# A change to a kernel

A Trainium2 kernel in Tile for eight cores. Each change is traced through the code before it is run; then its result is given, and at the end why.

## The kernel

This version passes the check below.

~~~python
from concourse import mybir, bass
from concourse.masks import make_identity
BF = mybir.dt.bfloat16
F32 = mybir.dt.float32
ALU = mybir.AluOpType
ACTF = mybir.ActivationFunctionType
AX = mybir.AxisListType
ENG = mybir.EngineType
HOLD = 12
EARLY = 28
HEAD = {29: (0, 0, 0), 30: (0, 1, 0), 31: (0, 0, 1), 32: (0, 1, 1)}
CORES = ("core_a", "core_b", "hbm")
def input_shard_spec():
    return {"adj": (CORES, None), "x": (CORES, None)}
def kernel(tc, ins, outs):
    nc = tc.nc
    with tc.sbuf_pool(name="sb", bufs=1) as sb, tc.sbuf_pool(name="wk", bufs=2) as wk, tc.psum_pool(
        name="ps", bufs=1
    ) as ps:
        ex = lambda n: [sb.tile([128, 8, 64], BF, name=f"{n}{t}") for t in range(5)]
        bufs = [ex(n) for n in ("zr", "zv", "va", "vb", "vc", "every")]
        shared = [r[:] for rr in bufs for r in rr]
        with tc.collective(replica_groups=[list(range(8))], shared_outs=shared, sems=30) as cc:
            with tc.manual_schedule(engines={ENG.PE, ENG.Activation, ENG.DVE, ENG.SP, ENG.Pool}):
                body(tc, nc, ins, outs[0], sb, wk, ps, cc, bufs)
def body(tc, nc, ins, out, sb, wk, ps, cc, bufs):
    zr, zv, va, vb, vc, every = bufs
    vecs = [zv, va, vb, vc]
    adj = ins["adj"]
    def obank(b):
        return ps.tile([128, 512], F32, name=f"o{b}", tag=f"o{b}", bufs=1)
    def sbank(k):
        return ps.tile([128, 512], F32, name=f"s{k}", tag=f"s{k}", bufs=1)
    turn = [0]
    def small():
        turn[0] += 1
        return sbank(turn[0] % 3)
    mm = nc.tensor.matmul
    V, S, P = nc.vector, nc.scalar, nc.gpsimd
    DR = sb.tile([64, 128], BF, name="DR")
    XO = sb.tile([128, 5, 64], BF, name="XO")
    Wst = sb.tile([128, 64], BF, name="Wst")
    par = sb.tile([128, 2], BF, name="par")
    A = sb.tile([128, 5, 5120], BF, name="A")
    av = adj[:, :].rearrange("(t i) c -> i t c", t=5)
    ld = nc.sync.dma_start
    def ldA(g0, g1, t0=0, t1=5):
        return ld(out=A[:, t0:t1, 128 * g0 : 128 * g1], in_=av[:, t0:t1, 128 * g0 : 128 * g1])
    ldA(0, 2)
    ld(out=DR[0:16, :], in_=ins["L0_gnn_diag_u"][:].rearrange("(g i) -> g i", i=128))
    ld(out=DR[16:40, :], in_=ins["L0_gnn_diag_i"][:].rearrange("(g i) -> g i", i=128))
    ld(out=XO[:], in_=ins["x"][:, :].rearrange("(t i) f -> i t f", t=5))
    ldA(2, 4)
    ldA(4, 6)
    ld(out=par[0:64, :], in_=ins["L0_gnn_par_u"][:].unsqueeze(0).broadcast_to([64, 2]))
    ld(out=par[64:128, :], in_=ins["L0_gnn_par_i"][:].unsqueeze(0).broadcast_to([64, 2]))
    for a, b in ((6, 8), (8, 10), (10, 14), (14, 18)):
        ldA(a, b)
    late = lambda **k: P.dma_start(**k)
    ident = sb.tile([128, 128], BF, name="ident")
    make_identity(nc, ident[:])
    late(out=Wst[0:64, :], in_=ins["L0_gnn_W_u"][:, :])
    late(out=Wst[64:128, :], in_=ins["L0_gnn_W_i"][:, :])
    WK = sb.tile([128, 4, 64], BF, name="WK")
    gam = sb.tile([128, 64], BF, name="gam")
    bet = sb.tile([128, 64], BF, name="bet")
    bia = sb.tile([128, 64], BF, name="bia")
    late(out=WK[0:64], in_=ins["L1_gnn_weight"][:, :, :].rearrange("k i o -> i k o"))
    late(out=WK[64:128], in_=ins["L1_gnn_weight"][:, :, :].rearrange("k i o -> i k o"))
    late(out=gam[:], in_=ins["L0_gnn_ln_gamma"][:].unsqueeze(0).broadcast_to([128, 64]))
    late(out=bet[:], in_=ins["L0_gnn_ln_beta"][:].unsqueeze(0).broadcast_to([128, 64]))
    late(out=bia[64:65, :], in_=ins["L1_gnn_bias"][:].unsqueeze(0))
    XB = sb.tile([128, 5, 64], F32, name="XB")
    RM = sb.tile([128, 3, 64], F32, name="RM")
    RC = sb.tile([128, 3, 64], BF, name="RC")
    w3m = sb.tile([128, 64], F32, name="w3m")
    rs = sb.tile([128, 3], F32, name="rs")
    X1T1 = sb.tile([128, 5, 128], BF, name="X1T1")
    T2P = sb.tile([128, 5, 128], BF, name="T2P")
    lo, hi = slice(0, 64), slice(64, 128)
    P.memset(RM[:], 0.0)
    P.memset(T2P[:], 0.0)
    P.memset(T2P[:, :, 64:65], 1.0)
    eps = sb.tile([128, 1], F32, name="eps")
    warm = sb.tile([128, 1], F32, name="warm")
    DU = sb.tile([128, 40], BF, name="DU")
    DI = sb.tile([128, 40], BF, name="DI")
    zero = sb.tile([128, 128], BF, name="zero")
    V.memset(zero[:], 0.0)
    heat = obank(4)
    for _ in range(22):
        mm(heat[:, 0:128], lhsT=zero[:], rhs=zero[:], start=True, stop=True)
    V.memset(eps[:], 1e-5)
    eps2 = sb.tile([128, 1], F32, name="eps2")
    V.memset(eps2[:], 1e-5 / 4096)
    V.memset(DU[:], 0.0)
    V.memset(DI[:], 0.0)
    S.activation(out=warm[:], in_=eps[:], func=ACTF.Sqrt, bias=eps[:], scale=1.0)
    pid = V.partition_id()
    AT = sb.tile([128, 40, 640], BF, name="AT")
    tev = [None] * 40
    def do_T(g):
        if g < EARLY:
            bank = obank(g % 5)
        else:
            k = (g - EARLY) % 5
            bank = obank(k + 2) if k < 3 else sbank(k - 2)
        ptb = bank[:].bitcast(BF)
        for t in range(5):
            nc.tensor.transpose(ptb[:, 128 * t : 128 * t + 128], A[:, t, 128 * g : 128 * g + 128], ident[:])
        tev[g] = (S.copy if g % 2 == 0 else V.tensor_copy)(out=AT[:, g, :], in_=ptb[:, 0:640])
    dps = small()
    nc.tensor.transpose(dps[:].bitcast(BF)[:, 0:40], DR[0:40, :], ident[0:40, 0:40])
    V.tensor_copy(out=DU[:, 0:16], in_=dps[:].bitcast(BF)[:, 0:16])
    V.tensor_copy(out=DI[:, 16:40], in_=dps[:].bitcast(BF)[:, 16:40])
    do_T(0)
    xps = small()[:].bitcast(BF)
    XOT = sb.tile([64, 5, 128], BF, name="XOT")
    for t in range(5):
        nc.tensor.transpose(xps[0:64, 128 * t : 128 * t + 128], XO[:, t, :], ident[:])
    S.copy(out=XOT[:], in_=xps[0:64, 0:640].rearrange("a (t b) -> a t b", t=5))
    XS = sb.tile([128, 5, 128], BF, name="XS")
    for j, D in enumerate((DU, DI)):
        V.tensor_tensor(
            out=XS[:, :, 64 * j : 64 * j + 64],
            in0=XO[:],
            in1=D[:, bass.ds(pid * 5, 5)].unsqueeze(2).broadcast_to([128, 5, 64]),
            op=ALU.mult,
        )
    Cm = sb.tile([64, 64], BF, name="Cm")
    V.tensor_scalar(out=Cm[:], in0=ident[0:64, 0:64], scalar1=1.0 / 64, scalar2=None, op0=ALU.subtract)
    do_T(1)
    xps2 = small()[:].bitcast(BF)
    XST = sb.tile([128, 5, 128], BF, name="XST")
    for t in range(5):
        nc.tensor.transpose(xps2[:, 128 * t : 128 * t + 128], XS[:, t, :], ident[:])
    V.tensor_copy(out=XST[:], in_=xps2[:, 0:640].rearrange("a (t b) -> a t b", t=5))
    wsum = sb.tile([128, 1], F32, name="wsum")
    wmean = sb.tile([128, 1], F32, name="wmean")
    p01 = sb.tile([128, 1], F32, name="p01")
    Wsc = sb.tile([128, 64], BF, name="Wsc")
    V.reduce_sum(out=wsum[:], in_=Wst[:], axis=AX.X)
    V.tensor_scalar(out=wmean[:], in0=wsum[:], scalar1=1.0 / 64, scalar2=None, op0=ALU.mult)
    V.tensor_tensor(out=p01[:], in0=par[:, 0:1], in1=par[:, 1:2], op=ALU.mult)
    V.tensor_scalar(
        out=Wsc[:], in0=Wst[:], scalar1=wmean[:], scalar2=p01[:], op0=ALU.subtract, op1=ALU.mult
    )
    for n in range(2, 6):
        do_T(n)
    EO = sb.tile([128, 5, 64], BF, name="EO")
    epsum = small()
    for t in range(5):
        mm(epsum[:, 64 * t : 64 * t + 64], lhsT=XOT[:, t, :], rhs=Cm[:], start=t == 0, stop=False, skip_group_check=True)
    for t in range(5):
        mm(epsum[:, 64 * t : 64 * t + 64], lhsT=XST[:, t, :], rhs=Wsc[:], start=False, stop=True, skip_group_check=True)
    V.tensor_copy(out=EO[:], in_=epsum[:, 0:320].rearrange("a (t f) -> a t f", t=5))
    zbank = [None] * 5
    ZS = sb.tile([128, 5, 8, 64], BF, name="ZS")
    ZM = sb.tile([128, 5, 64], BF, name="ZM")
    def do_Z(g):
        j, q = divmod(g, 8)
        if q == 0:
            zbank[j] = sbank(2 - j if j < 2 else (2 if j == 3 else 0))
        for t in range(5):
            mm(
                zbank[j][:, 64 * q : 64 * q + 64],
                lhsT=A[:, t, 128 * g : 128 * g + 128],
                rhs=EO[:, t, :],
                start=q == 0 and t == 0,
                stop=t == 4,
                skip_group_check=True,
            )
        if q == 7:
            S.copy(out=ZS[:, j], in_=zbank[j][:].rearrange("a (p f) -> a p f", p=8))
            inc = cc.remote_dma_broadcast_einops(
                zr[j][:], ZS[:, j], remote_sem=cc.sems[j], rearrange="R P S F -> S P R F"
            )
            cc.wait_inc(cc.sems[j], inc, acquire=[zr[j][:]])
    def share(k, t, src):
        sem = cc.sems[5 + 5 * k + t]
        inc = cc.remote_dma_broadcast_einops(vecs[k][t][:], src, remote_sem=sem, repeat="R P F -> S P R F")
        cc.wait_inc(sem, inc, acquire=[vecs[k][t][:]])
    def zsum(j):
        with nc.allow_low_precision(reason="sum of eight in f32, rounded once"):
            V.reduce_sum(out=ZM[:, j, :], in_=zr[j][:].rearrange("a q f -> a f q"), axis=AX.X)
        share(0, j, ZM[:, j, :])
    def params1():
        P.tensor_tensor(out=RM[lo, 0, :], in0=WK[lo, 0, :], in1=WK[lo, 2, :], op=ALU.subtract)
        P.tensor_scalar(out=w3m[hi], in0=WK[hi, 3, :], scalar1=-3.0, scalar2=None, op0=ALU.mult)
        P.tensor_tensor(out=RM[hi, 0, :], in0=WK[hi, 1, :], in1=w3m[hi], op=ALU.add)
        P.tensor_scalar(out=RM[lo, 1, :], in0=WK[lo, 3, :], scalar1=4.0, scalar2=None, op0=ALU.mult)
        P.tensor_scalar(out=RM[lo, 2, :], in0=WK[lo, 2, :], scalar1=2.0, scalar2=None, op0=ALU.mult)
        P.tensor_copy(out=RM[64:65, 2, :], in_=bia[64:65, :])
    XC = sb.tile([128, 5, 64], F32, name="XC")
    xs = sb.tile([128, 5], F32, name="xs")
    def params2():
        V.scalar_tensor_tensor(
            out=XB[:],
            in0=XO[:],
            scalar=2.0,
            in1=bet[:].unsqueeze(1).broadcast_to([128, 5, 64]),
            op0=ALU.mult,
            op1=ALU.add,
        )
        V.reduce_sum(out=xs[:], in_=XB[:], axis=AX.X)
        V.reduce_sum(out=rs[:], in_=RM[:], axis=AX.X)
        for dst, src, sm, n in ((XC, XB, xs, 5), (RC, RM, rs, 3)):
            V.scalar_tensor_tensor(
                out=dst[:],
                in0=sm[:].unsqueeze(2).broadcast_to([128, n, 64]),
                scalar=-1.0 / 64,
                in1=src[:],
                op0=ALU.mult,
                op1=ALU.add,
            )
    banks = [[None] * 5 for _ in range(4)]
    st = {}
    def unit(k, b, c):
        ent = banks[k][b]
        if ent is None:
            ent = banks[k][b] = [obank(b), True]
        for q in range(8):
            g = 8 * c + q if k == 0 else 5 * q + c
            mm(
                ent[0][:, 0:64],
                lhsT=AT[:, g, 128 * b : 128 * b + 128],
                rhs=vecs[k][c][:, q, :],
                start=ent[1],
                stop=True,
                skip_group_check=True,
            )
            ent[1] = False
    zn = 0
    for n in range(6, 40):
        do_T(n)
        lead = min(6, max(0, (n - 8) // 4))
        while n >= 8 and zn <= min(39, (n + lead) | 1):
            do_Z(zn)
            zn += 1
        if n == 19:
            params1()
        if n == 28:
            params2()
        g = n + HOLD
        if 18 <= g < 40 and g % 2 == 0:
            d = ldA(g, g + 2)
            if g < 34:
                tc.add_manual_dep(
                    d.ins,
                    tev[n].ins.name,
                    mybir.DependencyInfo(mybir.DependencyClass.Sync, mybir.DependencyReason.DATA),
                    reason="keep the queue short for the exchanges",
                )
        for j, m in enumerate((17, 20, 27, 33)):
            if n == m:
                zsum(j)
        if n == 36:
            zsum(4)
        if n in HEAD:
            unit(*HEAD[n])
    RAB, R3, R2 = (RC[:, k, :] for k in range(3))
    ev = []
    at = lambda time, fn: ev.append((time, len(ev), fn))
    aux = []
    def product(k, now, arrive, on_done):
        left = [set(range(5)) - {c for x, y, c in HEAD.values() if (x, y) == (k, b)} for b in range(5)]
        done = [None] * 5
        while any(left):
            while aux and aux[0][0] <= now:
                _, d, fn = aux.pop(0)
                at(now, fn)
                now += d
            for b in range(5):
                cs = [c for c in sorted(left[b], key=lambda c: arrive[c]) if arrive[c] <= now]
                if cs:
                    at(now, lambda b=b, c=cs[0]: unit(k, b, c))
                    left[b].remove(cs[0])
                    now += 0.265
                    if not left[b]:
                        done[b] = now
                        on_done(b, now)
                    break
            else:
                now = min([arrive[c] for b in range(5) for c in left[b]] + [a[0] for a in aux])
        return now, done
    def pe_task(time, dur, fn):
        aux.append((time, dur, fn))
        aux.sort(key=lambda a: a[0])
    def meansq(src, key):
        junk = wk.tile([128, 64], F32, name="junk", bufs=2)
        sd = wk.tile([128, 1], F32, name="sd", bufs=8)
        st["i", key] = S.activation(out=junk[:], in_=src, func=ACTF.Square, scale=0.125, accum_out=sd[:])
        st[key] = sd
    def root(key, scale=1.0, bias=eps):
        sd = st[key]
        st["r", key] = S.activation(out=sd[:], in_=sd[:], func=ACTF.Sqrt, bias=bias[:], scale=scale)
    def recip(key):
        V.reciprocal(out=st[key][:], in_=st[key][:])
    def lnA(t):
        hg = st["hg", t] = wk.tile([128, 64], F32, name="hg", bufs=3)
        mh = st["mh", t] = wk.tile([128, 1], F32, name="mh", bufs=3)
        V.scalar_tensor_tensor(
            out=hg[:],
            in0=banks[0][t][0][:, 0:64],
            scalar=1.0 / 64,
            in1=gam[:],
            op0=ALU.mult,
            op1=ALU.mult,
            accum_out=mh[:],
        )
    def lnB(t):
        y = st["y", t] = wk.tile([128, 64], F32, name="y", bufs=3)
        nm = st["nm", t] = wk.tile([128, 1], F32, name="nm", bufs=3)
        sd = st["A", t]
        V.scalar_tensor_tensor(
            out=y[:], in0=st["hg", t][:], scalar=sd[:], in1=XC[:, t, :], op0=ALU.mult, op1=ALU.add
        )
        V.tensor_scalar(
            out=nm[:], in0=st["mh", t][:], scalar1=sd[:], scalar2=-1.0 / 64, op0=ALU.mult, op1=ALU.mult
        )
    def lnS(t):
        junk = wk.tile([128, 64], F32, name="junk", bufs=2)
        sd = st["B", t] = wk.tile([128, 1], F32, name="sd", bufs=8)
        S.activation(
            out=junk[:], in_=st["y", t][:], func=ACTF.Square, bias=st["nm", t][:], scale=1.0, accum_out=sd[:]
        )
    T3 = sb.tile([128, 5, 64], BF, name="T3")
    X1, T1, T2 = X1T1[:, :, 0:64], X1T1[:, :, 64:128], T2P[:, :, 0:64]
    XT = sb.tile([128, 5, 128], BF, name="XT")
    V2T = sb.tile([128, 5, 128], BF, name="V2T")
    def lnC(t):
        V.tensor_scalar(
            out=X1[:, t, :],
            in0=st["y", t][:],
            scalar1=st["nm", t][:],
            scalar2=st["B", t][:],
            op0=ALU.add,
            op1=ALU.mult,
        )
        share(1, t, X1[:, t, :])
    def transp(src, dst, ts):
        pt = small()[:].bitcast(BF)
        n = len(ts)
        for k, t in enumerate(ts):
            nc.tensor.transpose(pt[:, 128 * k : 128 * k + 128], src[:, t, :], ident[:])
        S.copy(out=dst[:, ts[0] : ts[0] + n, :], in_=pt[:, 0 : 128 * n].rearrange("a (t b) -> a t b", t=n))
    def evac(k, t, dst):
        V.tensor_copy(out=dst[:, t, :], in_=banks[k][t][0][:, 0:64])
    arr = [[None] * 5 for _ in range(4)]
    last = [-9.0]
    def x1_done(t, now):
        c0 = last[0] = max(now + 0.1, last[0] + 1.30)
        at(c0, lambda: meansq(banks[0][t][0][:, 0:64], ("A", t)))
        at(c0 + 0.20, lambda: lnA(t))
        at(c0 + 0.20, lambda: root(("A", t), 1.0 / 4096, eps2))
        at(c0 + 0.55, lambda: recip(("A", t)))
        at(c0 + 0.75, lambda: lnB(t))
        at(c0 + 1.10, lambda: lnS(t))
        at(c0 + 1.30, lambda: root(("B", t), 1.0 / 64))
        at(c0 + 1.62, lambda: recip(("B", t)))
        at(c0 + 1.82, lambda: lnC(t))
        arr[1][t] = c0 + 3.2
    end, done = product(0, 0.0, [0, 0, 0, 0, 0.5], x1_done)
    def t1_done(t, now):
        at(now + 0.1, lambda: (evac(1, t, T1), share(2, t, T1[:, t, :])))
        arr[2][t] = now + 1.8
    end, done = product(1, end, arr[1], t1_done)
    def w3(t):
        h = small()
        mm(h[:, 0:64], lhsT=V2T[:, t, :], rhs=R3, start=True, stop=True)
        V.tensor_copy(out=T3[:, t, :], in_=h[:, 0:64])
        share(3, t, T3[:, t, :])
    def t2_done(t, now):
        at(now + 0.1, lambda: evac(2, t, T2))
        pe_task(now + 0.5, 0.07, lambda: transp(T2P, V2T, [t]))
        pe_task(now + 1.25, 0.04, lambda: w3(t))
        arr[3][t] = now + 2.8
    pe_task(arr[2][4] + 0.1, 0.33, lambda: transp(X1T1, XT, range(5)))
    end, done = product(2, end, arr[2], t2_done)
    def rest(t):
        if banks[3][t] is None:
            banks[3][t] = [obank(t), True]
        b = banks[3][t]
        for l, r in (
            (ident[:], X1[:, t, :]),
            (XT[:, t, :], RAB),
            (V2T[:, t, :], R2),
        ):
            mm(b[0][:, 0:64], lhsT=l, rhs=r, start=b[1], stop=True, skip_group_check=True)
            b[1] = False
    mine = [sb.tile([128, 64], BF, name=f"mine{t}") for t in range(5)]
    ov = out[:, :].rearrange("(p t i) f -> i p t f", p=8, i=128, t=5)
    def fin3(t):
        sd = st["F", t]
        recip(("F", t))
        st["fin", t] = V.tensor_scalar(
            out=mine[t][:], in0=banks[3][t][0][:, 0:64], scalar1=sd[:], scalar2=None, op0=ALU.mult
        )
        sem = cc.sems[25 + t]
        inc = cc.remote_dma_broadcast_einops(every[t][:], mine[t][:], remote_sem=sem, repeat="R P F -> S P R F")
        cc.wait_inc(sem, inc, acquire=[every[t][:]])
    lastf = [-9.0]
    def t3_done(t, now):
        now = lastf[0] = max(now, lastf[0] + 0.45)
        at(now + 0.10, lambda: meansq(banks[3][t][0][:, 0:64], ("F", t)))
        at(now + 0.45, lambda: root(("F", t)))
        at(now + 0.80, lambda: fin3(t))
    for t in range(5):
        pe_task(done[4] + 2.0 + 0.01 * t, 0.1, lambda t=t: rest(t))
    end, done = product(3, end, arr[3], t3_done)
    assert not aux
    for _, _, fn in sorted(ev, key=lambda e: e[:2]):
        fn()
    for t in range(5):
        d = nc.sync.dma_start(out=ov[:, :, t, :], in_=every[t][:])
        if t in (1, 2):
            first = st["fin", 3] if t == 1 else st["r", ("F", 4)]
            tc.add_manual_dep(
                d.ins,
                first.ins.name,
                mybir.DependencyInfo(mybir.DependencyClass.Sync, mybir.DependencyReason.DATA),
                reason="a send goes before this store",
            )
~~~

## The check

Each version is built for the chip and then run in the instruction-level simulator with its race detector on. The run must end, and the outputs must be finite and agree with the reference within bounds. A version can fail by a data race, a semaphore race, a deadlock, NaN or inf, wrong values, a read of memory that it has not written, or a refusal by the build. The simulator fills memory that was never written with NaN and refuses most reads of bytes that still belong to an earlier tile. Tile gives a tile its slot at its first write; tiles of one tag take their slots in the order in which the code first writes them, while other ready work may be reordered; a deadlock over slots is found when the kernel is built. The race detector takes semaphore waits and drains, with what follows from them, as order. Queue order serves between TensorE's matmuls and transposes, except in the row-tile case below; on another engine it does not order a compute instruction's write after an earlier compute instruction's read, whatever the distance. It also counts as data races, when nothing orders them, two engines on one PSUM bank and 32-partition quadrant, reads included; two matmuls from different row tiles of one tiling mode into one bank and quadrant; and two Pool instructions in which different Q7 cores both read or both write the same 16 partitions, the cores being counted from each operand's start partition. A wait on an engine's compute instruction covers its earlier compute instructions. Most reads of SBUF or PSUM bytes last written under another tensor's name are refused, padding included.

## Change 1, to the kernel above

~~~diff
--- before.py
+++ after.py
@@ -8,7 +8,7 @@
 ENG = mybir.EngineType
 HOLD = 12
 EARLY = 28
-HEAD = {29: (0, 0, 0), 30: (0, 1, 0), 31: (0, 0, 1), 32: (0, 1, 1)}
+HEAD = {}
 CORES = ("core_a", "core_b", "hbm")
 def input_shard_spec():
     return {"adj": (CORES, None), "x": (CORES, None)}
@@ -65,11 +65,12 @@
     gam = sb.tile([128, 64], BF, name="gam")
     bet = sb.tile([128, 64], BF, name="bet")
     bia = sb.tile([128, 64], BF, name="bia")
-    late(out=WK[0:64], in_=ins["L1_gnn_weight"][:, :, :].rearrange("k i o -> i k o"))
-    late(out=WK[64:128], in_=ins["L1_gnn_weight"][:, :, :].rearrange("k i o -> i k o"))
-    late(out=gam[:], in_=ins["L0_gnn_ln_gamma"][:].unsqueeze(0).broadcast_to([128, 64]))
-    late(out=bet[:], in_=ins["L0_gnn_ln_beta"][:].unsqueeze(0).broadcast_to([128, 64]))
-    late(out=bia[64:65, :], in_=ins["L1_gnn_bias"][:].unsqueeze(0))
+    def late_loads():
+        nc.sync.dma_start(out=WK[0:64], in_=ins["L1_gnn_weight"][:, :, :].rearrange("k i o -> i k o"))
+        nc.sync.dma_start(out=WK[64:128], in_=ins["L1_gnn_weight"][:, :, :].rearrange("k i o -> i k o"))
+        nc.sync.dma_start(out=gam[:], in_=ins["L0_gnn_ln_gamma"][:].unsqueeze(0).broadcast_to([128, 64]))
+        nc.sync.dma_start(out=bet[:], in_=ins["L0_gnn_ln_beta"][:].unsqueeze(0).broadcast_to([128, 64]))
+        nc.sync.dma_start(out=bia[64:65, :], in_=ins["L1_gnn_bias"][:].unsqueeze(0))
     XB = sb.tile([128, 5, 64], F32, name="XB")
     RM = sb.tile([128, 3, 64], F32, name="RM")
     RC = sb.tile([128, 3, 64], BF, name="RC")
@@ -203,16 +204,19 @@
             op1=ALU.add,
         )
         V.reduce_sum(out=xs[:], in_=XB[:], axis=AX.X)
+        center(XC, XB, xs, 5)
+    def params3():
         V.reduce_sum(out=rs[:], in_=RM[:], axis=AX.X)
-        for dst, src, sm, n in ((XC, XB, xs, 5), (RC, RM, rs, 3)):
-            V.scalar_tensor_tensor(
-                out=dst[:],
-                in0=sm[:].unsqueeze(2).broadcast_to([128, n, 64]),
-                scalar=-1.0 / 64,
-                in1=src[:],
-                op0=ALU.mult,
-                op1=ALU.add,
-            )
+        center(RC, RM, rs, 3)
+    def center(dst, src, sm, n):
+        V.scalar_tensor_tensor(
+            out=dst[:],
+            in0=sm[:].unsqueeze(2).broadcast_to([128, n, 64]),
+            scalar=-1.0 / 64,
+            in1=src[:],
+            op0=ALU.mult,
+            op1=ALU.add,
+        )
     banks = [[None] * 5 for _ in range(4)]
     st = {}
     def unit(k, b, c):
@@ -233,14 +237,14 @@
     zn = 0
     for n in range(6, 40):
         do_T(n)
-        lead = min(6, max(0, (n - 8) // 4))
+        lead = 2 if n >= 37 else 0
         while n >= 8 and zn <= min(39, (n + lead) | 1):
             do_Z(zn)
             zn += 1
-        if n == 19:
+        if n == 28:
+            late_loads()
+        if n == 39:
             params1()
-        if n == 28:
-            params2()
         g = n + HOLD
         if 18 <= g < 40 and g % 2 == 0:
             d = ldA(g, g + 2)
@@ -254,7 +258,7 @@
         for j, m in enumerate((17, 20, 27, 33)):
             if n == m:
                 zsum(j)
-        if n == 36:
+        if n == 39:
             zsum(4)
         if n in HEAD:
             unit(*HEAD[n])
@@ -346,21 +350,43 @@
         S.copy(out=dst[:, ts[0] : ts[0] + n, :], in_=pt[:, 0 : 128 * n].rearrange("a (t b) -> a t b", t=n))
     def evac(k, t, dst):
         V.tensor_copy(out=dst[:, t, :], in_=banks[k][t][0][:, 0:64])
+    at(0.3, params2)
+    at(9.0, params3)
     arr = [[None] * 5 for _ in range(4)]
-    last = [-9.0]
-    def x1_done(t, now):
-        c0 = last[0] = max(now + 0.1, last[0] + 1.30)
-        at(c0, lambda: meansq(banks[0][t][0][:, 0:64], ("A", t)))
-        at(c0 + 0.20, lambda: lnA(t))
-        at(c0 + 0.20, lambda: root(("A", t), 1.0 / 4096, eps2))
-        at(c0 + 0.55, lambda: recip(("A", t)))
-        at(c0 + 0.75, lambda: lnB(t))
-        at(c0 + 1.10, lambda: lnS(t))
-        at(c0 + 1.30, lambda: root(("B", t), 1.0 / 64))
-        at(c0 + 1.62, lambda: recip(("B", t)))
-        at(c0 + 1.82, lambda: lnC(t))
-        arr[1][t] = c0 + 3.2
-    end, done = product(0, 0.0, [0, 0, 0, 0, 0.5], x1_done)
+    def list_schedule(chains):
+        free = {"A": 0.0, "V": 0.0}
+        at_op = [0] * len(chains)
+        ready = [c[0] for c in chains]
+        while True:
+            best = None
+            for i, (_, ops) in enumerate(chains):
+                if at_op[i] < len(ops):
+                    e, d, lag, fn = ops[at_op[i]]
+                    key = (max(free[e], ready[i]), i)
+                    if best is None or key < best[0]:
+                        best = (key, i)
+            if best is None:
+                return ready
+            (s, i), _ = best
+            e, d, lag, fn = chains[i][1][at_op[i]]
+            at(s, fn)
+            free[e] = s + d
+            ready[i] = s + d + lag
+            at_op[i] += 1
+    def x1_chain(t):
+        return [
+            ("A", 0.20, 0.0, lambda: meansq(banks[0][t][0][:, 0:64], ("A", t))),
+            ("A", 0.19, 0.0, lambda: root(("A", t), 1.0 / 4096, eps2)),
+            ("V", 0.20, 0.0, lambda: lnA(t)),
+            ("V", 0.08, 0.12, lambda: recip(("A", t))),
+            ("V", 0.33, 0.13, lambda: lnB(t)),
+            ("A", 0.33, 0.0, lambda: lnS(t)),
+            ("A", 0.19, 0.14, lambda: root(("B", t), 1.0 / 64)),
+            ("V", 0.08, 0.12, lambda: recip(("B", t))),
+            ("V", 0.22, 0.0, lambda: lnC(t)),
+        ]
+    end, done = product(0, 0.0, [0, 0, 0, 0, 0.5], lambda t, now: None)
+    arr[1] = [e + 1.25 for e in list_schedule([(done[t] + 0.2, x1_chain(t)) for t in range(5)])]
     def t1_done(t, now):
         at(now + 0.1, lambda: (evac(1, t, T1), share(2, t, T1[:, t, :])))
         arr[2][t] = now + 1.8
~~~

### Trace

1. The diff in order, without judgement.
- `HEAD = {}`: no `unit` is issued in the load loop; `product(0, ...)` now owns all 25 pairs (b, c).
- `late_loads`: the five loads of WK (2), gam, bet and bia move from Pool's queue to `nc.sync`, inside a function.
- `params2` is split: XB/xs/XC stay, rs/RC go to `params3`, and `center` holds the shared op.
- The lead changes to `2 if n >= 37 else 0`; `late_loads` runs at n=28, `params1` at n=39, `zsum(4)` at n=39.
- `params2` becomes an event at 0.3 and `params3` one at 9.0.
- `x1_done` is replaced by `list_schedule` over five `x1_chain`s; this alters the order of ACT and DVE work and the use of tags junk, sd, hg, mh, y, nm.

2. Late loads: who writes WK, gam, bet, bia before the first read? They are issued at n=28. Readers are `params1` (n=39), `params2` (event, after the loop) and `lnA` (event). All come later in code, so each read carries a tracked dependency. On SP, the last `ldA` is g=38 at n=26, and the only loads hung on `tev[n]` have g<34, with n<=20. Nothing that SP waits for needs these five loads first, so there is no cycle.

3. Is the move to SP legal? The Trainium skill's DMA page ties casts to the GpSimd queue. The printed lines do not give the dtype of `L1_gnn_weight` or `L0_gnn_ln_gamma`. The passing code loads `x`, `adj`, `L0_gnn_diag_u` and `L0_gnn_par_u` into BF tiles through `nc.sync`, so those inputs are already bf16. No line shows the others to differ, but this remains a residual doubt. Shapes are plain: WK is 64 partitions of 4x64, with 128-byte runs.

4. Pool neighbours. After the removal, Pool's compute is the identity, three memsets, and later `params1`, and its plain loads are the two Wst loads. Memset of RM starts at partition 0 while `RM[hi, 0, :]` starts at 64, so different cores write one group. The first `params1` instruction overwrites RM bytes that the RM memset wrote, a tracked write after write, and it also waits for WK. Those dependencies existed at n=19 and are carried to n=39. No wait was removed with the loads.

5. Does each `zsum(j)` follow its eighth `do_Z`? With lead 0, n=8 runs g=0..9, n=10 runs 10 and 11, n=14 reaches 15, n=22 reaches 23, n=30 reaches 31. n=36 reaches 37; n=37 gives min(39, 39)=39. `zsum` is called at 17, 20, 27, 33, 39, against g=7 (n=8), 15 (14), 23 (22), 31 (30), 39 (37). Each follows. A for g=38,39 was loaded at n=26, so that read is written too.

6. PSUM slots with the smaller lead. zbank: j=0 s2, j=1 s1, j=2 s0, j=3 s2, j=4 s0. Late transposes use s1 at g=31, 36 and s2 at g=32, 37. Could `do_T(32)` on s2 wait for zbank[3], still unfinished on PE? `do_Z(31)` and its `S.copy` are issued at n=30, before `do_T(32)`. zbank[2] ends at n=22 and zbank[4] starts at n=32. zbank[1] ends at n=14, before g=31. No cycle there.

7. `product(0)` by hand: b=0 takes c=0..3 at 0, 0.265, 0.53, 0.795 and c=4 at 1.06; done=1.325. The rest finish at 2.65, 3.975, 5.3, 6.625. Banks o0..o4 were last used by transposes up to g=39 in the loop, evacuated in earlier code. `start=ent[1]` is True on the first matmul of each bank only.

8. `list_schedule`, chains ready at 1.525, 2.85, 4.175, 5.5, 6.825.
- Chain 0: meansq 1.525, root 1.725, lnA 1.915, recip 2.115, lnB 2.315, lnS 2.775, root 3.105, recip 3.435, lnC 3.635.
- Chain 1: meansq 3.295, lnA 3.855, lnB 4.255, lnS 4.715, lnC 5.575.
- Chain 2: meansq 4.175, lnA 4.585, lnB 4.985, lnS 5.445, lnC 6.305.
- Chain 3: meansq 5.965, lnA 6.525, lnB 6.925, lnS 7.385, lnC 8.245.
- Chain 4: meansq 6.825, lnA 7.255, lnB 7.655, lnS 8.115, lnC 8.975.

9. Can three buffers of hg, mh, y, nm lock DVE? lnA(3) at 6.525 needs hg 0, freed by lnB(0) at 2.315; lnA(4) needs lnB(1) at 4.255. lnB(3) at 6.925 needs y 0 and nm 0, freed by lnC(0) at 3.635; lnB(4) needs lnC(1) at 5.575. All frees are earlier in DVE order. For sd, the order is A0 B0 A1 A2 B1 B2 A3 A4 B3 B4: the ninth (B3, 7.385) takes A0's slot, the tenth takes B0's. Both are free by then. junk is written on ACT alone and never read.

10. Bank reuse across products: is banks[0][b] read before `unit(1, b, ...)` is placed? arr[1] is 5.105, 7.045, 7.775, 9.715, 10.445. Product 1 starts at 6.625 with (0,0), then (1,0) at 6.89, (0,1) at 7.155, (1,1) at 7.42, (2,0) at 7.685, (3,0) at 9.01. Bank 4 comes last, from 11.925. lnA(4) at 7.255 and lnA(3) at 6.525 precede their reuses. Product 1 ends at 13.25; evac(1,4) sits at 13.35, and the first bank-4 unit of product 2 comes after the other banks have been served, so later.

11. Does `unit(1, b, c)` follow `share(1, c)`? lnC ends at arr[1][c]-1.25, so each share is earlier in code: lnC(4) at 8.975 against 10.445.

12. RC: written by `params3` at 9.0; the first readers are `w3` and `rest`. Both are queued from product 2 results, which start at 13.25. RM was finished at n=39. XC is written at 0.3 and first read at lnB(0), 2.315. `center` is defined before either event runs, and its operands are unchanged from the old loop.

13. Chain arithmetic and closures: ops still run meansq, root, lnA, recip, lnB, lnS, root, recip, lnC, so sd is rooted before recip and y is written before lnS. `x1_chain(t)` binds t per call. lnA now follows root, which only reorders two bank readers; both stay tracked on one tile.

14. Tail: product 2 serves bank 4 last, so `rest` at done[4]+2.0 follows every V2T transpose. `w3(4)` at done[4]+1.25 and `rest` at up to +2.04 both precede arr[3][4] at +2.8, so `assert not aux` holds. Semaphore numbers and increments are untouched.

15. Weighing: no place gives a certain fault. The riskiest new access is the three-slot rotation under interleaved chains, closed by the frees in step 9; next is the bank reuse at lnA(4), closed by 7.255 against 11.925. The unseen dtype of the moved loads leaves the main doubt. The forecast is that the version passes.

Verdict before the run: it passes the check (chance of passing: 86 in 100).

### Result

The version passed the check.

## Why change 1 passed

A near version read memory that it had not written, or went out of bounds:

~~~text
concourse.bass_interp.WorkerFailure: Worker process crashed during simulation: 1 (exit code 1), 3 (exit code 1), 5 (exit code 1), 7 (exit code 1), 8 (exit code 1)
Worker 1 raised RuntimeError: Attempt to read data for sbuf tensor zr4_107 (id: 10) accessed memory that's uninitialized
(The other workers' errors are in this exception's `raised`, and on stderr.)
~~~

From that version to this one:

~~~diff
--- before.py
+++ after.py
@@ -259,5 +259,5 @@
             if n == m:
                 zsum(j)
-        if n == 36:
+        if n == 39:
             zsum(4)
         if n in HEAD:
~~~

The place that could most easily break is the read of `zr[4]`. `do_Z` sends bank 4 and calls `cc.wait_inc(..., acquire=[zr[j][:]])` only at g=39. `wait_inc` executes nothing itself here: of this core's reads and writes of the acquired buffer, only the later ones wait for the count.

With `lead = 2 if n >= 37 else 0`, n=36 stops at `36 | 1` = 37. At n=37 the limit is `39 | 1` = 39, so g=38 and 39 run there. `zsum(4)` under `if n == 39:` is therefore traced after the acquire, and its `V.reduce_sum` waits.

In the near version the call stood at n=36. It read `zr[4]` before g=38 and 39, before the send and before the acquire. Nothing ordered the read after the peers' writes, and the simulator reported "sbuf tensor zr4_107 (id: 10) accessed memory that's uninitialized". The message names the buffer; that the reader is `zsum(4)` follows from the code.

The kernel before the change could keep n=36 because its lead, `min(6, ...)`, was 6 at n=32, and `(32 + 6) | 1` = 39 had already been reached at that n=32. The deciding rule comes from the settled meaning of `cc.wait_inc`, the trip counts from the code.

On a chip. No chip run of this version is shown, and a pass in the simulator leaves that open.

The trace in hindsight. Step 5 decided it: it sets the call at 39 against g=39 sent at n=37. Step 15 ranked the slot rotation and bank reuse as riskiest and did not name this read.

Step 13 is false in "only reorders two bank readers": `root` reads and writes `sd`, not the bank. The bank readers are `meansq` and `lnA`, and their order is unchanged.

The times in steps 7 to 11 recount correctly. Step 3 rested on unprinted dtypes; the pass settles that the build accepted the five moved loads on `nc.sync`. It also settles, for the build, that the rotation of step 9 does not lock.

To carry over. When a change delays the producing trips of a software-pipelined loop, recount for each exchange the trip that issues its send and `cc.wait_inc`, and check that every read of the acquired buffer is traced after it.
